# A change to a kernel

A Trainium2 kernel in Tile. Each change is traced through the code before it is run; then its result is given, and at the end why.

## The kernel

This version passes the check below.

~~~python
import math
from contextlib import ExitStack
import numpy as np
import concourse.bass as bass
import concourse.tile as tile
from concourse import mybir
from concourse.masks import make_identity
from concourse._compat import with_exitstack
F32 = mybir.dt.float32
BF16 = mybir.dt.bfloat16
U32 = mybir.dt.uint32
AF = mybir.ActivationFunctionType
ALU = mybir.AluOpType
AX = mybir.AxisListType
PSUM = bass.MemoryType.PSUM
P = 128
BANK = 512
LN_EPS = 1e-5
TINY = 1e-15
MAXNORM = float(np.float32(1.0 - 1e-3))
ZMAX = float(np.float32(1.0 - 1e-5))
NEG_LN_UMIN = -math.log(1.0 - ZMAX * ZMAX)
DIST_MIN = 1e-13
SERIES_BELOW = 0.04
def spans(start, stop, step):
    return [(a, min(a + step, stop)) for a in range(start, stop, step)]
@with_exitstack
def gnn_stack(ctx: ExitStack, tc: tile.TileContext, t, out: bass.AP):
    nc = tc.nc
    N, D = t["x"].shape
    assert D == P
    NT = -(-N // P)
    NFULL = N // P
    rows = [min(P, N - i * P) for i in range(NT)]
    adj, adjT = t["adj"], t["adjT"]
    const = ctx.enter_context(tc.tile_pool(name="const", bufs=1))
    keep = ctx.enter_context(tc.tile_pool(name="keep", bufs=1))
    ident = const.tile([P, P], F32, name="ident")
    make_identity(nc, ident)
    def weight(name, k0=0):
        w = const.tile([P, D], F32, name=f"w_{name}_{k0}")
        nc.sync.dma_start(out=w, in_=t[name][k0:k0 + P, :])
        return w
    def column(name):
        c = const.tile([P, 1], F32, name=f"col_{name}")
        nc.sync.dma_start(out=c, in_=t[name].rearrange("(p o) -> p o", o=1))
        return c
    def across(name):
        n = t[name].shape[0]
        r = const.tile([P, n], F32, name=f"row_{name}")
        nc.gpsimd.dma_start(out=r, in_=t[name].partition_broadcast(P))
        return r
    x = keep.tile([P, NT, D], F32, name="x")
    nc.vector.memset(x[:, NT - 1, :], 0.0)
    if NFULL:
        nc.sync.dma_start(out=x[:, :NFULL, :], in_=t["x"][:NFULL * P, :].rearrange("(n p) d -> p n d", p=P))
    if NFULL < NT:
        nc.sync.dma_start(out=x[:rows[-1], NT - 1, :], in_=t["x"][NFULL * P:, :])
    def wide(v, n=D):
        return v[:, :, None].to_broadcast([v.shape[0], v.shape[1], n])
    def over_tiles(r, n=NT, p=P):
        return r[:p, None, :].to_broadcast([p, n, r.shape[1]])
    def groups():
        g = [(a, b, P) for a, b in spans(0, NFULL, BANK // D)]
        if NFULL < NT:
            g.append((NFULL, NT, rows[-1]))
        return g
    class Values:
        def __init__(self, pool, tag):
            self.pool, self.tag, self.n = pool, tag, 0
        def new(self, like=None):
            self.n += 1
            shape = [P, NT] if like is None else list(like.shape)
            return self.pool.tile(shape, F32, name=f"{self.tag}{self.n}")
        def tt(self, a, b, op):
            o = self.new(a)
            nc.vector.tensor_tensor(o, a, b, op=op)
            return o
        def mul(self, a, b):
            return self.tt(a, b, ALU.mult)
        def add(self, a, b):
            return self.tt(a, b, ALU.add)
        def ts(self, a, s1, op0, s2=None, op1=ALU.bypass):
            o = self.new(a)
            nc.vector.tensor_scalar(o, a, s1, s2, op0=op0, op1=op1)
            return o
        def act(self, a, func, **kw):
            o = self.new(a)
            nc.scalar.activation(o, a, func, **kw)
            return o
        def recip(self, a):
            o = self.new(a)
            nc.vector.reciprocal(o, a)
            return o
        def sqrt(self, a):
            s = self.act(a, AF.Sqrt)
            q = self.mul(a, self.recip(s))
            return self.ts(self.add(s, q), 0.5, ALU.mult)
        def norm(self, sq):
            return self.sqrt(self.ts(sq, TINY * TINY, ALU.max))
        def shrink(self, n):
            return self.ts(self.recip(self.ts(n, TINY, ALU.max)), MAXNORM, ALU.mult, 1.0, ALU.min)
        def artanh_over(self, z):
            zc = self.ts(z, ZMAX, ALU.min)
            q = self.recip(self.ts(zc, -1.0, ALU.mult, 1.0, ALU.add))
            q = self.mul(self.ts(zc, 1.0, ALU.add), q)
            a = self.ts(self.act(q, AF.Ln), 0.5, ALU.mult)
            f = self.mul(a, self.recip(z))
            s = self.mul(z, z)
            p = self.ts(s, 1.0 / 9.0, ALU.mult, 1.0 / 7.0, ALU.add)
            for c in (1.0 / 5.0, 1.0 / 3.0, 1.0):
                p = self.ts(self.mul(p, s), c, ALU.add)
            m = self.ts(s, SERIES_BELOW, ALU.is_lt)
            nc.vector.copy_predicated(f, m.bitcast(U32), p)
            return f
        def rowsum(self, src):
            o = self.new()
            nc.vector.tensor_reduce(o, src, AX.X, ALU.add)
            return o
    def scaled(dst, src, v):
        nc.vector.tensor_tensor(dst, src, wide(v), op=ALU.mult)
    def layernorm(dst, src, tmp, V):
        mu = V.ts(V.rowsum(src), 1.0 / D, ALU.mult)
        nc.vector.tensor_tensor(dst, src, wide(mu), op=ALU.subtract)
        nc.scalar.activation(tmp, dst, AF.Square)
        sd = V.sqrt(V.ts(V.rowsum(tmp), 1.0 / D, ALU.mult, LN_EPS, ALU.add))
        scaled(dst, dst, V.recip(sd))
    def affine(dst, g, b):
        nc.vector.tensor_tensor(dst, dst, over_tiles(g), op=ALU.mult)
        nc.vector.tensor_tensor(dst, dst, over_tiles(b), op=ALU.add)
    def transposed(dst, src, psum):
        for n, (a, b, r) in enumerate(groups()):
            ps = psum.tile([P, BANK], F32, name="ps")
            for i in range(a, b):
                nc.tensor.transpose(ps[:, (i - a) * P:(i - a) * P + r], src[:r, i, :], ident[:r, :r])
            w = (b - a - 1) * P + r
            (nc.scalar.copy if n % 2 else nc.vector.tensor_copy)(dst[:, a * P:a * P + w], ps[:, :w])
    def linear_T(dst, w, src, psum, bias=None):
        for a, b in spans(0, N, BANK):
            ps = psum.tile([P, BANK], F32, name="ps")
            nc.tensor.matmul(ps[:, :b - a], w, src[:, a:b], start=True, stop=True)
            if bias is None:
                nc.vector.tensor_copy(dst[:, a:b], ps[:, :b - a])
            else:
                nc.scalar.activation(dst[:, a:b], ps[:, :b - a], AF.Identity, bias=bias)
    def linear_rows(dst, terms, psum, bias=None):
        nc.vector.memset(dst[:, NT - 1, :], 0.0)
        for a, b, r in groups():
            ps = psum.tile([P, BANK // D, D], F32, name="ps")
            for i in range(a, b):
                for k, (src, w) in enumerate(terms):
                    nc.tensor.matmul(ps[:r, i - a, :], src[:, i * P:i * P + r], w,
                                     start=k == 0, stop=k == len(terms) - 1)
            if bias is None:
                nc.vector.tensor_copy(dst[:r, a:b, :], ps[:r, :b - a, :])
            else:
                nc.vector.tensor_tensor(dst[:r, a:b, :], ps[:r, :b - a, :], over_tiles(bias, b - a, r), op=ALU.add)
    with ExitStack() as l0:
        wp = l0.enter_context(tc.tile_pool(name="l0", bufs=1))
        aggT = wp.tile([P, N], F32, name="aggT")
        xT = wp.tile([P, N], F32, name="xT")
        msg_s, msg_d = weight("L0_msg_wT", 0), weight("L0_msg_wT", P)
        upd_x, upd_a = weight("L0_upd_wT", 0), weight("L0_upd_wT", P)
        msg_b = column("L0_gnn_msg_b")
        upd_b, ln_w, ln_b = across("L0_gnn_upd_b"), across("L0_gnn_ln_w"), across("L0_gnn_ln_b")
        with ExitStack() as msg:
            mp = msg.enter_context(tc.tile_pool(name="msg", bufs=1))
            ap_ = msg.enter_context(tc.tile_pool(name="adjrows", bufs=2))
            gp = msg.enter_context(tc.tile_pool(name="gelu", bufs=3))
            psum = msg.enter_context(tc.tile_pool(name="ps_l0", bufs=2, space=PSUM))
            pbc = msg.enter_context(tc.tile_pool(name="ps_bc", bufs=2, space=PSUM))
            RG = 32
            sel = mp.tile([3 * RG, RG], BF16, name="sel")
            nc.vector.tensor_add(sel, ident[:3 * RG, 0:RG], ident[:3 * RG, RG:2 * RG])
            nc.vector.tensor_add(sel, sel, ident[:3 * RG, 2 * RG:3 * RG])
            sT = mp.tile([P, N], F32, name="sT")
            dT = mp.tile([P, N], F32, name="dT")
            transposed(xT, x, psum)
            linear_T(sT, msg_s, xT, psum, bias=msg_b)
            linear_T(dT, msg_d, xT, psum)
            HALF = -(-N // 2)
            halves = spans(0, N, HALF)
            part = mp.tile([P, N, len(halves)], F32, name="part")
            for g0 in range(0, N, RG):
                r0 = min(g0, N - RG)
                a = ap_.tile([3 * RG, N], F32, name="a")
                for k in range(3):
                    nc.sync.dma_start(out=a[k * RG:(k + 1) * RG, :], in_=adj[r0:r0 + RG, :])
                s = ap_.tile([3 * RG, N], BF16, name="s")
                nc.gpsimd.tensor_copy(s, a)
                for n in (2 * RG, RG):
                    nc.gpsimd.tensor_tensor(a[:n, :], a[:n, :], s[:n, :], op=ALU.subtract)
                    nc.gpsimd.tensor_copy(s[:n, :], a[:n, :])
                for i in range(g0, min(g0 + RG, N)):
                    one = sel[:, i - r0:i - r0 + 1].to_broadcast([3 * RG, P])
                    g = gp.tile([P, N], F32, name="g")
                    nc.scalar.activation(g, dT, AF.Gelu, bias=sT[:, i:i + 1])
                    for h, (b0, b1) in enumerate(halves):
                        bc = pbc.tile([P, HALF], F32, name="bc")
                        for c0, c1 in spans(b0, b1, BANK):
                            nc.tensor.matmul(bc[:, c0 - b0:c1 - b0], one, s[:, c0:c1], start=True, stop=True)
                        nc.vector.scalar_tensor_tensor(
                            g[:, b0:b1], g[:, b0:b1], 1.0, bc[:, :b1 - b0], op0=ALU.mult, op1=ALU.mult,
                            accum_out=part[:, i, h:h + 1])
            nc.vector.tensor_add(aggT, part[:, :, 0], part[:, :, 1])
        with ExitStack() as upd:
            rp = upd.enter_context(tc.tile_pool(name="upd", bufs=1))
            psum = upd.enter_context(tc.tile_pool(name="ps_upd", bufs=4, space=PSUM))
            V = Values(rp, "v0_")
            h = rp.tile([P, NT, D], F32, name="h")
            tmp = rp.tile([P, NT, D], F32, name="tmp")
            linear_rows(h, [(xT, upd_x), (aggT, upd_a)], psum, bias=upd_b)
            nc.scalar.activation(h, h, AF.Gelu)
            nc.vector.tensor_add(h, h, x)
            layernorm(h, h, tmp, V)
            affine(h, ln_w, ln_b)
            nc.vector.tensor_add(x, x, h)
            layernorm(x, x, tmp, V)
    with ExitStack() as l1:
        wp = l1.enter_context(tc.tile_pool(name="l1", bufs=1))
        stream = l1.enter_context(tc.tile_pool(name="adj1", bufs=3))
        xT = wp.tile([P, N], F32, name="xT")
        qT = wp.tile([P, N], F32, name="qT")
        kT = wp.tile([P, N], F32, name="kT")
        aggT = wp.tile([P, N], F32, name="aggT")
        mrow = wp.tile([P, NT, D], F32, name="mrow")
        w_msg, w_q, w_k = weight("L1_gnn_W_msg"), weight("L1_gnn_W_q"), weight("L1_gnn_W_k")
        upd_x, upd_a = weight("L1_gnn_W_upd", 0), weight("L1_gnn_W_upd", P)
        msg_bc, msg_br = column("L1_gnn_b_msg"), across("L1_gnn_b_msg")
        gate_b = across("L1_gnn_gate_bias")
        upd_b, gamma, beta = across("L1_gnn_b_upd"), across("L1_gnn_ln_gamma"), across("L1_gnn_ln_beta")
        with ExitStack() as pre:
            pp = pre.enter_context(tc.tile_pool(name="pre1", bufs=1))
            psum = pre.enter_context(tc.tile_pool(name="ps_pre1", bufs=4, space=PSUM))
            mT = pp.tile([P, N], F32, name="mT")
            transposed(xT, x, psum)
            linear_T(mT, w_msg, xT, psum, bias=msg_bc)
            linear_T(qT, w_q, mT, psum)
            linear_T(kT, w_k, mT, psum)
            linear_rows(mrow, [(xT, w_msg)], psum, bias=msg_br)
        with ExitStack() as att:
            gp = att.enter_context(tc.tile_pool(name="gates", bufs=2))
            pacc = att.enter_context(tc.tile_pool(name="ps_agg1", bufs=1, space=PSUM))
            plog = att.enter_context(tc.tile_pool(name="ps_log", bufs=2, space=PSUM))
            acc = pacc.tile([P, N], F32, name="acc")
            for j, r in enumerate(rows):
                at = stream.tile([P, N], F32, name="at")
                nc.sync.dma_start(out=at[:r, :], in_=adjT[j * P:j * P + r, :])
                w = gp.tile([P, N], F32, name="w")
                for a, b in spans(0, N, BANK):
                    lg = plog.tile([P, BANK], F32, name="lg")
                    nc.tensor.matmul(lg[:r, :b - a], kT[:, j * P:j * P + r], qT[:, a:b], start=True, stop=True)
                    nc.scalar.activation(w[:r, a:b], lg[:r, :b - a], AF.Sigmoid, bias=gate_b[:r, :],
                                         scale=1.0 / math.sqrt(D))
                nc.vector.tensor_mul(w[:r, :], w[:r, :], at[:r, :])
                nc.vector.tensor_mul(w[:r, :], w[:r, :], at[:r, :])
                for a, b in spans(0, N, BANK):
                    nc.tensor.matmul(acc[:, a:b], mrow[:r, j, :], w[:r, a:b], start=j == 0, stop=j == NT - 1)
            for a, b in spans(0, N, BANK):
                nc.vector.tensor_copy(aggT[:, a:b], acc[:, a:b])
        with ExitStack() as upd:
            rp = upd.enter_context(tc.tile_pool(name="upd1", bufs=1))
            psum = upd.enter_context(tc.tile_pool(name="ps_upd1", bufs=4, space=PSUM))
            V = Values(rp, "v1_")
            h = rp.tile([P, NT, D], F32, name="h")
            tmp = rp.tile([P, NT, D], F32, name="tmp")
            linear_rows(h, [(xT, upd_x), (aggT, upd_a)], psum, bias=upd_b)
            nc.vector.tensor_relu(h, h)
            layernorm(h, h, tmp, V)
            affine(h, gamma, beta)
            nc.vector.tensor_add(x, x, h)
            layernorm(x, x, tmp, V)
    with ExitStack() as l2:
        wp = l2.enter_context(tc.tile_pool(name="l2", bufs=1))
        V = Values(wp, "v2_")
        h = wp.tile([P, NT, D], F32, name="h")
        w_T, bias = weight("L2_WT"), across("L2_gnn_b")
        att_l, att_r, att_b = across("L2_gnn_att_wl"), across("L2_gnn_att_wr"), across("L2_gnn_att_b")
        def mobius_add(dst, a, y, sumv, aa, yy, tmp):
            nc.vector.tensor_tensor(sumv, a, y, op=ALU.add)
            nc.scalar.activation(tmp, sumv, AF.Square)
            ss = V.rowsum(tmp)
            ba = V.ts(aa, -1.0, ALU.mult, 1.0, ALU.add)
            by = V.ts(yy, -1.0, ALU.mult, 1.0, ALU.add)
            den = V.add(ss, V.mul(ba, by))
            rden = V.recip(V.ts(den, TINY, ALU.max))
            scaled(tmp, a, V.mul(ss, rden))
            scaled(dst, sumv, V.mul(ba, rden))
            nc.vector.tensor_add(dst, dst, tmp)
        with ExitStack() as pre:
            pp = pre.enter_context(tc.tile_pool(name="pre2", bufs=1))
            psum = pre.enter_context(tc.tile_pool(name="ps_pre2", bufs=4, space=PSUM))
            xT = pp.tile([P, N], F32, name="xT")
            u = pp.tile([P, NT, D], F32, name="u")
            tmp = pp.tile([P, NT, D], F32, name="tmp")
            sv = pp.tile([P, NT, D], F32, name="sv")
            yb = pp.tile([P, NT, D], F32, name="yb")
            def squares(src):
                nc.scalar.activation(tmp, src, AF.Square)
                return V.rowsum(tmp)
            transposed(xT, x, psum)
            n0 = V.norm(squares(x))
            s0 = V.shrink(n0)
            xn = V.ts(V.mul(n0, s0), TINY, ALU.max)
            linear_rows(u, [(xT, w_T)], psum)
            scaled(u, u, s0)
            q = squares(u)
            mxn = V.norm(q)
            th = V.act(V.mul(mxn, V.artanh_over(xn)), AF.Tanh)
            k1 = V.mul(V.mul(th, V.recip(mxn)), V.shrink(th))
            scaled(u, u, k1)
            uu = V.mul(q, V.mul(k1, k1))
            bsq = pp.tile([P, D], F32, name="bsq")
            nc.scalar.activation(bsq, bias, AF.Square)
            bs = V.new(bias[:, 0:1])
            nc.vector.tensor_reduce(bs, bsq, AX.X, ALU.add)
            bn = V.norm(bs)
            bth = V.act(bn, AF.Tanh)
            bk = V.mul(V.mul(bth, V.recip(bn)), V.shrink(bth))
            by = pp.tile([P, D], F32, name="by")
            nc.vector.tensor_scalar(by, bias, bk, None, op0=ALU.mult)
            nc.vector.tensor_copy(yb, over_tiles(by))
            mobius_add(h, u, yb, sv, uu, squares(yb), tmp)
            scaled(h, h, V.shrink(V.norm(squares(h))))
            x2 = squares(h)
            bv = V.ts(x2, -1.0, ALU.mult, 1.0, ALU.add)
            lnb = V.act(bv, AF.Ln)
            f = V.artanh_over(V.norm(x2))
            score = []
            for w in (att_l, att_r):
                nc.vector.tensor_tensor(tmp, h, over_tiles(w), op=ALU.mult)
                score.append(V.mul(f, V.rowsum(tmp)))
            sl = V.ts(score[0], att_b, ALU.add)
            sr = score[1]
        VT = wp.tile([P, N], F32, name="VT")
        MT = wp.tile([2, N], F32, name="MT")
        with ExitStack() as att:
            ap2 = att.enter_context(tc.tile_pool(name="pairs1", bufs=1))
            hT = ap2.tile([P, N], F32, name="hT")
            bB = ap2.tile([P, N], F32, name="bB")
            lnB = ap2.tile([P, N], F32, name="lnB")
            slB = ap2.tile([P, N], F32, name="slB")
            aux = [ap2.tile([2, N], F32, name=f"aux{k}") for k in range(2)]
            xz = ap2.tile([P, NT, 2], F32, name="xz")
            oz = ap2.tile([P, 2], F32, name="oz")
            nc.vector.memset(xz, 0.0)
            nc.vector.tensor_copy(xz[:, :, 0], x2)
            nc.vector.memset(oz[:, 0:1], 0.0)
            nc.vector.memset(oz[:, 1:2], 1.0)
            with tc.tile_pool(name="ps_tr2", bufs=4, space=PSUM) as psum:
                transposed(hT, h, psum)
                pair = [ap2.tile([P, NT, 2], F32, name=f"pair{k}") for k in range(2)]
                for k in range(2):
                    nc.vector.memset(pair[k], 1.0)
                    nc.vector.tensor_scalar(pair[k][:, :, k], x2, -0.5, None, op0=ALU.mult)
                jobs = [(dst, P, lambda i, r, v=v: v[:r, i:i + 1].to_broadcast([r, P]))
                        for dst, v in ((bB, bv), (lnB, lnb), (slB, sl))]
                jobs += [(aux[k], 2, lambda i, r, k=k: pair[k][:r, i, :]) for k in range(2)]
                for dst, m, src in jobs:
                    for n, (a, b, r) in enumerate(groups()):
                        ps = psum.tile([P, BANK], F32, name="ps")
                        for i in range(a, b):
                            nc.tensor.transpose(ps[:m, (i - a) * P:(i - a) * P + r], src(i, r), ident[:r, :r])
                        w = (b - a - 1) * P + r
                        (nc.scalar.copy if n % 2 else nc.vector.tensor_copy)(dst[:, a * P:a * P + w], ps[:m, :w])
            CW = -(-N // 3)
            ep = att.enter_context(tc.tile_pool(name="pairs", bufs=2))
            stream = att.enter_context(tc.tile_pool(name="adj2", bufs=3))
            pacc = att.enter_context(tc.tile_pool(name="ps_acc2", bufs=1, space=PSUM))
            pg = att.enter_context(tc.tile_pool(name="ps_g", bufs=2, space=PSUM))
            for c0, c1 in spans(0, N, CW):
                cw = c1 - c0
                accV = pacc.tile([P, CW], F32, name="accV")
                accM = pacc.tile([2, CW], F32, name="accM")
                for j, r in enumerate(rows):
                    j0 = j * P
                    at = stream.tile([P, CW], F32, name="at")[:r, :cw]
                    nc.sync.dma_start(out=at, in_=adjT[j0:j0 + r, c0:c1])
                    gram = pg.tile([P, CW], F32, name="gram")
                    for a, b in spans(0, cw, BANK):
                        nc.tensor.matmul(gram[:r, a:b], hT[:, j0:j0 + r], hT[:, c0 + a:c0 + b], start=True, stop=False)
                        nc.tensor.matmul(gram[:r, a:b], aux[0][:, j0:j0 + r], aux[1][:, c0 + a:c0 + b],
                                         start=False, stop=True)
                    def work(name):
                        return ep.tile([P, CW], F32, name=name)[:r, :cw]
                    dist, den, tq, y, e, v, s2, p = (
                        work(n) for n in ("dist", "den", "tq", "y", "e", "v", "s2", "p"))
                    nc.vector.tensor_scalar(dist, gram[:r, :cw], -2.0, DIST_MIN, op0=ALU.mult, op1=ALU.max)
                    nc.vector.scalar_tensor_tensor(den, bB[:r, c0:c1], bv[:r, j:j + 1], dist,
                                                   op0=ALU.mult, op1=ALU.add)
                    nc.gpsimd.tensor_mul(tq, dist, den)
                    nc.scalar.activation(y, tq, AF.Ln)
                    nc.scalar.activation(y, y, AF.Exp, scale=-0.5)
                    nc.scalar.activation(e, y, AF.Square)
                    nc.vector.tensor_mul(e, e, tq)
                    nc.vector.scalar_tensor_tensor(y, e, 3.0, y, op0=ALU.subtract, op1=ALU.mult)
                    nc.vector.scalar_tensor_tensor(dist, dist, -1.0, y, op0=ALU.mult, op1=ALU.mult)
                    nc.scalar.activation(s2, dist, AF.Square, scale=0.5)
                    nc.vector.tensor_scalar(e, dist, 2.0 * ZMAX, None, op0=ALU.min)
                    nc.scalar.activation(e, e, AF.Ln, bias=1.0, scale=0.5)
                    nc.scalar.activation(v, den, AF.Ln)
                    nc.vector.scalar_tensor_tensor(v, v, lnb[:r, j:j + 1], lnB[:r, c0:c1],
                                                   op0=ALU.subtract, op1=ALU.subtract)
                    nc.gpsimd.tensor_scalar(v, v, NEG_LN_UMIN, 0.0, op0=ALU.min, op1=ALU.max)
                    nc.vector.scalar_tensor_tensor(v, e, 2.0, v, op0=ALU.mult, op1=ALU.add)
                    nc.gpsimd.tensor_scalar(p, s2, 1.0 / 9.0, 1.0 / 7.0, op0=ALU.mult, op1=ALU.add)
                    nc.gpsimd.tensor_mul(p, p, s2)
                    nc.vector.scalar_tensor_tensor(p, p, 1.0 / 5.0, s2, op0=ALU.add, op1=ALU.mult)
                    nc.vector.scalar_tensor_tensor(p, p, 1.0 / 3.0, s2, op0=ALU.add, op1=ALU.mult)
                    nc.vector.scalar_tensor_tensor(p, p, 1.0, dist, op0=ALU.add, op1=ALU.mult)
                    nc.gpsimd.tensor_scalar(s2, s2, SERIES_BELOW, None, op0=ALU.is_lt)
                    nc.vector.copy_predicated(v, s2.bitcast(U32), p)
                    wt = tq
                    nc.scalar.activation(wt, slB[:r, c0:c1], AF.Sigmoid, bias=sr[:r, j:j + 1])
                    nc.gpsimd.tensor_mul(wt, wt, at)
                    nc.gpsimd.tensor_mul(wt, wt, y)
                    nc.vector.tensor_mul(wt, wt, v)
                    nc.vector.tensor_mul(den, den, wt)
                    for a, b in spans(0, cw, BANK):
                        nc.tensor.matmul(accV[:, a:b], h[:r, j, :], wt[:, a:b], start=j == 0, stop=j == NT - 1)
                        nc.tensor.matmul(accM[:, a:b], xz[:r, j, :], wt[:, a:b], start=j == 0, stop=False)
                        nc.tensor.matmul(accM[:, a:b], oz[:r, :], den[:, a:b], start=False, stop=j == NT - 1)
                for a, b in spans(0, cw, BANK):
                    nc.vector.tensor_copy(VT[:, c0 + a:c0 + b], accV[:, a:b])
                    nc.scalar.copy(MT[:, c0 + a:c0 + b], accM[:, a:b])
        with ExitStack() as fin:
            fp = fin.enter_context(tc.tile_pool(name="fin2", bufs=1))
            psum = fin.enter_context(tc.tile_pool(name="ps_fin2", bufs=3, space=PSUM))
            pm = fin.enter_context(tc.tile_pool(name="ps_m2", bufs=1, space=PSUM))
            u = fp.tile([P, NT, D], F32, name="u")
            tmp = fp.tile([P, NT, D], F32, name="tmp")
            sv = fp.tile([P, NT, D], F32, name="sv")
            nc.vector.memset(u[:, NT - 1, :], 0.0)
            sums = fp.tile([P, NT, 2], F32, name="sums")
            nc.vector.memset(sums, 0.0)
            ms = pm.tile([P, NT, 2], F32, name="ms")
            for a, b, r in groups():
                ps = psum.tile([P, BANK // D, D], F32, name="ps")
                for i in range(a, b):
                    nc.tensor.transpose(ps[:r, i - a, :], VT[:, i * P:i * P + r], ident)
                    nc.tensor.transpose(ms[:r, i, :], MT[:, i * P:i * P + r], ident[:2, :2])
                nc.vector.tensor_copy(u[:r, a:b, :], ps[:r, :b - a, :])
            for a, b, r in groups():
                nc.vector.tensor_copy(sums[:r, a:b, :], ms[:r, a:b, :])
            def squares(src):
                nc.scalar.activation(tmp, src, AF.Square)
                return V.rowsum(tmp)
            bX = V.mul(bv, sums[:, :, 0])
            kh = V.mul(V.ts(bv, 0.25, ALU.mult), V.add(bX, sums[:, :, 1]))
            kv = V.ts(V.mul(bv, bv), -0.25, ALU.mult)
            scaled(u, u, kv)
            scaled(tmp, h, kh)
            nc.vector.tensor_add(u, u, tmp)
            uu = squares(u)
            un = V.norm(uu)
            th = V.act(V.mul(un, V.recip(V.ts(bv, TINY, ALU.max))), AF.Tanh)
            k3 = V.mul(th, V.recip(un))
            scaled(u, u, k3)
            mobius_add(u, h, u, sv, x2, V.mul(uu, V.mul(k3, k3)), tmp)
            n = V.norm(squares(u))
            s = V.shrink(n)
            n = V.ts(V.mul(n, s), TINY, ALU.max)
            scaled(u, u, V.mul(s, V.artanh_over(n)))
            nc.vector.tensor_relu(u, u)
            n = V.norm(squares(u))
            th = V.act(n, AF.Tanh)
            scaled(u, u, V.mul(V.mul(th, V.recip(n)), V.shrink(th)))
            nc.vector.tensor_add(x, x, u)
            layernorm(x, x, tmp, V)
    with ExitStack() as l3:
        wp = l3.enter_context(tc.tile_pool(name="l3", bufs=1))
        held = l3.enter_context(tc.tile_pool(name="adj3", bufs=1))
        stream = l3.enter_context(tc.tile_pool(name="adj3s", bufs=2))
        pacc = l3.enter_context(tc.tile_pool(name="ps_acc3", bufs=1, space=PSUM))
        psum = l3.enter_context(tc.tile_pool(name="ps_l3", bufs=2, space=PSUM))
        w3, b3 = weight("L3_gnn_W"), across("L3_gnn_b")
        V = Values(wp, "v3_")
        nT = wp.tile([P, N], F32, name="nT")
        x1 = wp.tile([P, NT, D], F32, name="x1")
        tmp = wp.tile([P, NT, D], F32, name="tmp")
        HELD = min(NT, 10)
        kept = {}
        def neighbours(src, order):
            acc = pacc.tile([P, N], F32, name="acc")
            for n, j in enumerate(order):
                r = rows[j]
                if j in kept:
                    at = kept[j]
                else:
                    if j >= NT - HELD:
                        at = kept[j] = held.tile([P, N], F32, name=f"held{j}")
                    else:
                        at = stream.tile([P, N], F32, name="at")
                    nc.sync.dma_start(out=at[:r, :], in_=adjT[j * P:j * P + r, :])
                for a, b in spans(0, N, BANK):
                    nc.tensor.matmul(acc[:, a:b], src[:r, j, :], at[:r, a:b], start=n == 0, stop=n == NT - 1)
            for k, (a, b) in enumerate(spans(0, N, BANK)):
                (nc.scalar.copy if k % 2 else nc.vector.tensor_copy)(nT[:, a:b], acc[:, a:b])
        def swish(dst):
            linear_rows(dst, [(nT, w3)], psum, bias=b3)
            nc.scalar.activation(tmp, dst, AF.Sigmoid)
            nc.vector.tensor_mul(dst, dst, tmp)
        neighbours(x, range(NT))
        swish(x1)
        neighbours(x1, range(NT - 1, -1, -1))
        swish(x1)
        nc.vector.tensor_add(x, x, x1)
        layernorm(x, x, tmp, V)
        if NFULL:
            nc.sync.dma_start(out=out[:NFULL * P, :].rearrange("(n p) d -> p n d", p=P), in_=x[:, :NFULL, :])
        if NFULL < NT:
            nc.sync.dma_start(out=out[NFULL * P:, :], in_=x[:rows[-1], NT - 1, :])
_TRANSPOSED = {
    "adjT": "adj",
    "L0_msg_wT": "L0_gnn_msg_w",
    "L0_upd_wT": "L0_gnn_upd_w",
    "L2_WT": "L2_gnn_W",
}
_REPLACED = ("L0_gnn_msg_w", "L0_gnn_upd_w", "L2_gnn_W")
def kernel(**inputs):
    import concourse.bacc as bacc
    from concourse.bass_utils import run_bass_kernel_spmd
    laid = {k: np.ascontiguousarray(v) for k, v in inputs.items() if k not in _REPLACED}
    laid |= {k: np.ascontiguousarray(np.asarray(inputs[v]).T) for k, v in _TRANSPOSED.items()}
    nc = bacc.Bacc("TRN2", target_bir_lowering=False, num_devices=1)
    arrays, args = {}, {}
    for name, a in laid.items():
        arrays[f"in_{name}"] = a
        args[name] = nc.dram_tensor(f"in_{name}", a.shape, mybir.dt.from_np(a.dtype), kind="ExternalInput").ap()
    out = nc.dram_tensor("out_0", laid["x"].shape, F32, kind="ExternalOutput").ap()
    with tile.TileContext(nc) as tc:
        gnn_stack(tc, args, out)
    r = run_bass_kernel_spmd(nc, [arrays], core_ids=[0])
    return r.results[0]["out_0"]
~~~

## The check

Each version is built for the chip and then run in the instruction-level simulator with its race detector on. The run must end, and the outputs must be finite and agree with the reference within bounds. A version can fail by a data race, a semaphore race, a deadlock, NaN or inf, wrong values, a read of memory that it has not written, or a refusal by the build. The simulator fills memory that was never written with NaN and refuses most reads of bytes that still belong to an earlier tile. Tile gives a tile its slot at its first write; tiles of one tag take their slots in the order in which the code first writes them, while other ready work may be reordered; a deadlock over slots is found when the kernel is built.

## Change 1, to the kernel above

~~~diff
--- before.py
+++ after.py
@@ -155,24 +155,310 @@
                 nc.vector.tensor_copy(dst[:r, a:b, :], ps[:r, :b - a, :])
             else:
                 nc.vector.tensor_tensor(dst[:r, a:b, :], ps[:r, :b - a, :], over_tiles(bias, b - a, r), op=ALU.add)
+    NB = 24
+    JB = -(-N // NB)
+    NFB = N // JB
+    CAP, RG = 4, P // 4
+    NC = P // RG
+    OV = 24
+    EDGE = float(P)
     with ExitStack() as l0:
         wp = l0.enter_context(tc.tile_pool(name="l0", bufs=1))
         aggT = wp.tile([P, N], F32, name="aggT")
-        xT = wp.tile([P, N], F32, name="xT")
         msg_s, msg_d = weight("L0_msg_wT", 0), weight("L0_msg_wT", P)
         upd_x, upd_a = weight("L0_upd_wT", 0), weight("L0_upd_wT", P)
-        msg_b = column("L0_gnn_msg_b")
+        msg_b, msg_br = column("L0_gnn_msg_b"), across("L0_gnn_msg_b")
         upd_b, ln_w, ln_b = across("L0_gnn_upd_b"), across("L0_gnn_ln_w"), across("L0_gnn_ln_b")
+        bad_n = wp.tile([1, 1], mybir.dt.int32, name="bad_n")
         with ExitStack() as msg:
             mp = msg.enter_context(tc.tile_pool(name="msg", bufs=1))
+            dram = msg.enter_context(tc.tile_pool(name="tables", bufs=1, space=bass.MemoryType.DRAM))
+            d_tab = dram.tile([NB * JB, D], F32, name="d_tab")
+            s_tab = dram.tile([NT * P, D], F32, name="s_tab")
+            s3_tab = dram.tile([NT, 3, RG, NC, D], BF16, name="s3_tab")
+            tri = mp.tile([JB, JB + 1], BF16, name="tri")
+            trif = mp.tile([JB, JB + 1], F32, name="trif")
+            nc.vector.memset(trif, 1.0)
+            nc.gpsimd.affine_select(
+                out=trif[:, :JB], in_=trif[:, :JB], compare_op=ALU.is_gt, fill=0.0, base=0,
+                pattern=[[1, JB]], channel_multiplier=-1)
+            nc.vector.scalar_tensor_tensor(
+                trif[:, :JB], ident[:JB, :JB], EDGE, trif[:, :JB], op0=ALU.mult, op1=ALU.add)
+            nc.vector.tensor_copy(tri, trif)
+            same = mp.tile([3 * RG, CAP, RG], BF16, name="same")
+            for q in range(3):
+                eye = ident[q * RG:(q + 1) * RG, q * RG:(q + 1) * RG]
+                nc.vector.tensor_copy(same[q * RG:(q + 1) * RG, :, :],
+                                      eye[:, None, :].to_broadcast([RG, CAP, RG]))
+            own = mp.tile([P, RG], F32, name="own")
+            nc.vector.tensor_add(own, ident[:, 0:RG], ident[:, RG:2 * RG])
+            nc.vector.tensor_add(own, own, ident[:, 2 * RG:3 * RG])
+            nc.vector.tensor_add(own, own, ident[:, 3 * RG:4 * RG])
+            d3 = [mp.tile([JB, NB, D], BF16, name=f"d3_{q}") for q in range(3)]
+            bad = mp.tile([P, NT], F32, name="bad")
+            with ExitStack() as pre:
+                pp = pre.enter_context(tc.tile_pool(name="pre0", bufs=1))
+                psum = pre.enter_context(tc.tile_pool(name="ps_pre0", bufs=4, space=PSUM))
+                xT = pp.tile([P, N], F32, name="xT")
+                s = pp.tile([P, NT, D], F32, name="s")
+                d = pp.tile([JB, NB, D], F32, name="d")
+                transposed(xT, x, psum)
+                linear_rows(s, [(xT, msg_s)], psum, bias=msg_br)
+                nc.vector.memset(d[:, NB - 1, :], 0.0)
+                blocks = [(a, b, JB) for a, b in spans(0, NFB, BANK // D)]
+                if NFB < NB:
+                    blocks.append((NFB, NB, N - NFB * JB))
+                for n, (a, b, r) in enumerate(blocks):
+                    ps = psum.tile([P, BANK // D, D], F32, name="ps")
+                    for i in range(a, b):
+                        nc.tensor.matmul(ps[:r, i - a, :], xT[:, i * JB:i * JB + r], msg_d, start=True, stop=True)
+                    (nc.scalar.copy if n % 2 else nc.vector.tensor_copy)(d[:r, a:b, :], ps[:r, :b - a, :])
+                nc.sync.dma_start(out=d_tab.rearrange("(b p) d -> p b d", p=JB), in_=d)
+                nc.sync.dma_start(out=s_tab.rearrange("(n p) d -> p n d", p=P), in_=s)
+                s_q = [pp.tile([P, NT, D], BF16, name=f"s_q{q}") for q in range(3)]
+                for v, parts in ((d, d3), (s, s_q)):
+                    for q, part in enumerate(parts):
+                        nc.scalar.copy(part, v)
+                        if q < 2:
+                            nc.vector.tensor_tensor(v, v, part, op=ALU.subtract)
+                for q in range(3):
+                    for c in range(NC):
+                        nc.sync.dma_start(out=s3_tab[:, q, :, c, :].rearrange("t i d -> i t d"),
+                                          in_=s_q[q][c * RG:(c + 1) * RG, :, :])
+            HB = NB // 3
+            PB = BANK // P
+            lp = msg.enter_context(tc.tile_pool(name="load", bufs=2))
+            ap_ = msg.enter_context(tc.tile_pool(name="rowsof", bufs=4))
+            mk = msg.enter_context(tc.tile_pool(name="masks", bufs=3))
+            sl_ = msg.enter_context(tc.tile_pool(name="third", bufs=4))
+            sp = msg.enter_context(tc.tile_pool(name="rest", bufs=1))
+            gp = msg.enter_context(tc.tile_pool(name="fetch", bufs=5))
+            vp = msg.enter_context(tc.tile_pool(name="values", bufs=3))
+            ep = msg.enter_context(tc.tile_pool(name="slots", bufs=6))
+            wp_ = msg.enter_context(tc.tile_pool(name="weights", bufs=3))
+            p_misc = msg.enter_context(tc.tile_pool(name="ps_misc", bufs=2, space=PSUM))
+            p_slot = msg.enter_context(tc.tile_pool(name="ps_slot", bufs=3, space=PSUM))
+            p_wt = msg.enter_context(tc.tile_pool(name="ps_wt", bufs=2, space=PSUM))
+            p_out = msg.enter_context(tc.tile_pool(name="ps_out", bufs=1, space=PSUM))
+            class Rows:
+                def __init__(self, t):
+                    self.t, self.r0, self.r = t, t * P, rows[t]
+                    third = range(NB // HB)
+                    self.at, self.mask, self.rk, self.S = ([None for _ in third] for _ in range(4))
+                    self.rem, self.parts, self.ps = {}, {}, {}
+                    self.ar, self.far, self.ix = {}, {}, {}
+                def when(self):
+                    base = (self.t - 1) * NB
+                    yield base - HB - 2, self.load_s
+                    for h in range(NB // HB):
+                        b = base + h * HB
+                        yield b - 2 * HB + 3, lambda h=h: self.load(h)
+                        yield b, lambda h=h: self.find(h)
+                        yield b + 1, lambda h=h: self.rank(h)
+                        yield b + 2, lambda h=h: self.keep_rank(h)
+                        for k in range(CAP):
+                            yield b + 3 + k // 2, lambda h=h, k=k: self.slot(h, k)
+                        yield b + 3, lambda h=h: self.last_part(h)
+                        for n in range(2):
+                            m = 2 * h + n
+                            yield b - 4 + 3 * n, lambda m=m: self.load_row(m)
+                            yield b + 4 + 2 * n, lambda m=m: self.rank_row(m)
+                            yield b + 5 + 2 * n, lambda m=m: self.past(m)
+                            yield b + 6 + 2 * n, lambda m=m: self.largest_of(m)
+                    b = base + NB + 3
+                    yield b, self.largest
+                    for n in range(OV // 8):
+                        yield b - 1 + n * 2, lambda n=n: self.start_far(n)
+                        yield b + 1 + n * 2, lambda n=n: self.fetch(n)
+                    yield b + 2 + 2 * (OV // 8), self.check
+                    b = base + 2 * NB + 6
+                    for n in range(OV // 8):
+                        yield b + n * 5, lambda n=n: self.far_gelu(n)
+                        for k in range(0, 8, 2):
+                            yield b + n * 5 + 1 + k // 2, lambda n=n, k=k: self.far_sum(n, k, k + 2)
+                    yield b + 5 * (OV // 8) + 1, self.turn
+                    yield b + 5 * (OV // 8) + 2, self.close
+                def load_s(self):
+                    self.s3 = vp.tile([3 * RG, NC, D], BF16, name="s3")
+                    nc.sync.dma_start(out=self.s3, in_=s3_tab[self.t].rearrange("q i c d -> (q i) c d"))
+                def load(self, h):
+                    r0, r = self.r0, self.r
+                    a = self.at[h] = lp.tile([JB, HB, P], F32, name="at")
+                    b0, b1 = h * HB, min((h + 1) * HB, NFB)
+                    if r < P:
+                        nc.vector.memset(a, 0.0)
+                    elif b1 < (h + 1) * HB:
+                        nc.vector.memset(a[:, HB - 1, :], 0.0)
+                    nc.sync.dma_start(
+                        out=a[:, :b1 - b0, :r],
+                        in_=adjT[b0 * JB:b1 * JB, r0:r0 + r].rearrange("(b p) i -> p b i", p=JB))
+                    if b1 < (h + 1) * HB:
+                        nc.sync.dma_start(out=a[:N - NFB * JB, HB - 1, :r], in_=adjT[NFB * JB:, r0:r0 + r])
+                def find(self, h):
+                    a = self.at[h]
+                    self.mask[h] = mk.tile([JB, HB, P], BF16, name="mask")
+                    nc.vector.tensor_scalar(self.mask[h], a, 0.0, None, op0=ALU.not_equal)
+                    self.parts[h] = [sl_.tile([JB, HB, P], BF16, name=f"part{q}") for q in range(3)]
+                    nc.scalar.copy(self.parts[h][0], a)
+                def rank(self, h):
+                    self.ps[h] = []
+                    for c in range(0, HB, PB):
+                        ps = p_misc.tile([P, PB, P], F32, name="ps")
+                        nc.tensor.matmul(ps[:JB], tri[:, :JB], self.mask[h][:, c:c + PB, :], start=True, stop=True)
+                        self.ps[h].append(ps)
+                    rem = self.rem[h] = lp.tile([JB, HB, P], F32, name="rem")
+                    nc.vector.tensor_tensor(rem, self.at[h], self.parts[h][0], op=ALU.subtract)
+                def keep_rank(self, h):
+                    rk = self.rk[h] = sp.tile([JB, HB, P], BF16, name="rk")
+                    for n, ps in enumerate(self.ps[h]):
+                        nc.scalar.copy(rk[:, n * PB:(n + 1) * PB, :], ps[:JB])
+                    nc.scalar.copy(self.parts[h][1], self.rem[h])
+                def slot(self, h, k):
+                    if k == 0:
+                        self.S[h] = sl_.tile([JB, HB, NC, CAP, RG], BF16, name="S")
+                    nc.vector.tensor_scalar(
+                        self.S[h][:, :, :, k, :], self.rk[h].rearrange("p b (c i) -> p b c i", c=NC), EDGE + k, None,
+                        op0=ALU.is_equal)
+                def last_part(self, h):
+                    nc.vector.tensor_tensor(self.parts[h][2], self.rem[h], self.parts[h][1], op=ALU.subtract)
+                def load_row(self, m):
+                    n_in = min((m + 1) * PB * JB, N) - m * PB * JB
+                    ar = self.ar[m] = ap_.tile([P, PB, JB], F32, name="ar")
+                    if self.r < P or n_in < PB * JB:
+                        nc.vector.memset(ar, 0.0)
+                    nc.sync.dma_start(out=ar.rearrange("p b j -> p (b j)")[:self.r, :n_in],
+                                      in_=adj[self.r0:self.r0 + self.r, m * PB * JB:m * PB * JB + n_in])
+                def rank_row(self, m):
+                    ps = self.ps[m, "row"] = p_misc.tile([P, PB, P], F32, name="ps")
+                    for b in range(m * PB, (m + 1) * PB):
+                        nc.tensor.matmul(ps[:, b % PB, :JB + 1], self.mask[b // HB][:, b % HB, :], tri,
+                                         start=True, stop=True)
+                def past(self, m):
+                    if m == 0:
+                        self.o = sp.tile([P, NB, JB], F32, name="o")
+                        self.cand = vp.tile([P, NB, 8], F32, name="cand")
+                        self.count = vp.tile([P, NB], F32, name="count")
+                    ps, b = self.ps[m, "row"], slice(m * PB, (m + 1) * PB)
+                    nc.vector.scalar_tensor_tensor(self.o[:, b, :], ps[:, :, :JB], EDGE + CAP, self.ar[m],
+                                                   op0=ALU.is_ge, op1=ALU.mult)
+                    nc.vector.tensor_scalar(self.count[:, b], ps[:, :, JB], -float(CAP), 0.0,
+                                            op0=ALU.add, op1=ALU.max)
+                def largest_of(self, m):
+                    for b in range(m * PB, (m + 1) * PB):
+                        nc.vector.max(self.cand[:, b, :], self.o[:, b, :])
+                def largest(self):
+                    c = self.cand.rearrange("p g e -> p (g e)")
+                    self.v = vp.tile([P, OV], F32, name="v")
+                    for e in range(0, OV, 8):
+                        nc.vector.max(self.v[:, e:e + 8], c)
+                        if e + 8 < OV:
+                            nc.vector.match_replace(c, self.v[:, e:e + 8], c, 0.0)
+                def check(self):
+                    some = vp.tile([P, OV], F32, name="some")
+                    twin = vp.tile([P, OV], F32, name="twin")
+                    n = vp.tile([P, 3], F32, name="n")
+                    nc.vector.tensor_scalar(some, self.v, 0.0, None, op0=ALU.is_gt)
+                    nc.vector.tensor_tensor(twin[:, 1:], self.v[:, 1:], self.v[:, :OV - 1], op=ALU.is_equal)
+                    nc.vector.tensor_tensor(twin[:, 1:], twin[:, 1:], some[:, 1:], op=ALU.mult)
+                    nc.vector.tensor_reduce(n[:, 0:1], some, AX.X, ALU.add)
+                    nc.vector.tensor_reduce(n[:, 1:2], twin[:, 1:], AX.X, ALU.add)
+                    nc.vector.tensor_reduce(n[:, 2:3], self.count, AX.X, ALU.add)
+                    nc.vector.tensor_tensor(n[:, 2:3], n[:, 2:3], n[:, 0:1], op=ALU.subtract)
+                    nc.vector.tensor_tensor(bad[:, self.t:self.t + 1], n[:, 2:3], n[:, 1:2], op=ALU.add)
+                def start_far(self, n):
+                    g = self.far[n] = gp.tile([P, 8, D], F32, name="far")
+                    nc.sync.dma_start(
+                        out=g, in_=s_tab[self.r0:self.r0 + P, :][:, None, :].to_broadcast([P, 8, D]))
+                def fetch(self, n):
+                    ix = gp.tile([P, 8], U32, name="ix")
+                    nc.vector.max_index(ix, self.v[:, n * 8:n * 8 + 8], self.o.rearrange("p b j -> p (b j)"))
+                    for k in range(8):
+                        nc.gpsimd.indirect_dma_start(
+                            out=self.far[n][:, k, :], out_offset=None, in_=d_tab[:, :],
+                            in_offset=bass.IndirectOffsetOnAxis(ap=ix[:, k:k + 1], axis=0),
+                            compute_op=ALU.add)
+                def far_gelu(self, n):
+                    nc.scalar.activation(self.far[n], self.far[n], AF.Gelu)
+                def far_sum(self, n, k0, k1):
+                    for k in range(k0, k1):
+                        w = self.v[:, n * 8 + k:n * 8 + k + 1]
+                        nc.vector.scalar_tensor_tensor(
+                            self.agg, self.far[n][:, k, :], w, self.agg, op0=ALU.mult, op1=ALU.add)
+                def turn(self):
+                    self.ps_t = p_misc.tile([P, PB, P], F32, name="ps")
+                    nc.tensor.transpose(self.ps_t[:, 0, :], self.agg, ident)
+                def close(self):
+                    nc.scalar.copy(aggT[:, self.r0:self.r0 + self.r], self.ps_t[:, 0, :self.r])
+                def pick(self, b):
+                    h, n = divmod(b, HB)
+                    sl = p_slot.tile([P, NC, D], F32, name="sl")
+                    nc.tensor.matmul(sl, same, self.s3, start=True, stop=False)
+                    if b % 2 == 0:
+                        self.wt = p_wt.tile([P, 2, NC, RG], F32, name="wt")
+                    for c in range(NC):
+                        S = self.S[h][:, n, c, :, :]
+                        for q in range(3):
+                            nc.tensor.matmul(sl[:, c, :], S, d3[q][:, b, :], start=False,
+                                             stop=c == NC - 1 and q == 2)
+                        for q in range(3):
+                            nc.tensor.matmul(self.wt[:, b % 2, c, :], S, self.parts[h][q][:, n, c * RG:(c + 1) * RG],
+                                             start=q == 0, stop=q == 2)
+                    return sl
+                def add_up(self, b, g, W):
+                    if b == 0:
+                        self.acc = p_out.tile([P, D], F32, name="acc")
+                    for c in range(NC):
+                        nc.tensor.matmul(self.acc[c * RG:(c + 1) * RG, :], W[:, b % 2, c, :], g[:, c, :],
+                                         start=b == 0, stop=b == NB - 1)
+                    if b == NB - 1:
+                        self.agg = vp.tile([P, D], F32, name="agg")
+                        nc.scalar.copy(self.agg, self.acc)
+            LAG = 3
+            R = [Rows(i) for i in range(NT)]
+            steps = sorted(((g, n, step) for n, (g, step) in enumerate(x for v in R for x in v.when())),
+                           key=lambda x: x[:2])
+            with tc.manual_schedule():
+                late = []
+                for block in range(NT * NB):
+                    i, b = divmod(block, NB)
+                    if b % 2 == 0:
+                        W = wp_.tile([P, 2, NC, RG], F32, name="W")
+                    while steps and steps[0][0] < block:
+                        steps.pop(0)[2]()
+                    sl = R[i].pick(b)
+                    while steps and steps[0][0] == block:
+                        steps.pop(0)[2]()
+                    g = ep.tile([P, NC, D], F32, name="g")
+                    nc.scalar.activation(g, sl, AF.Gelu)
+                    if b % 2:
+                        nc.vector.tensor_tensor(
+                            W, R[i].wt, own[:, None, None, :].to_broadcast([P, 2, NC, RG]), op=ALU.mult)
+                    late.append((R[i], b, g, W))
+                    if len(late) > LAG:
+                        v, *job = late.pop(0)
+                        v.add_up(*job)
+                for v, *job in late:
+                    v.add_up(*job)
+                for _, _, step in steps:
+                    step()
+            most = vp.tile([P, 1], F32, name="most")
+            ones = vp.tile([P, 1], F32, name="ones")
+            nc.vector.memset(ones, 1.0)
+            nc.vector.tensor_reduce(most, bad, AX.X, ALU.add)
+            ps = p_misc.tile([P, BANK // P, P], F32, name="ps")
+            nc.tensor.matmul(ps[:1, 0, :1], ones, most, start=True, stop=True)
+            nc.vector.tensor_copy(bad_n, ps[:1, 0, :1])
+        n_bad = nc.values_load(bad_n[0:1, 0:1])
+        with tc.If(n_bad > 0), ExitStack() as msg:
+            mp = msg.enter_context(tc.tile_pool(name="all", bufs=1))
             ap_ = msg.enter_context(tc.tile_pool(name="adjrows", bufs=2))
             gp = msg.enter_context(tc.tile_pool(name="gelu", bufs=3))
             psum = msg.enter_context(tc.tile_pool(name="ps_l0", bufs=2, space=PSUM))
             pbc = msg.enter_context(tc.tile_pool(name="ps_bc", bufs=2, space=PSUM))
-            RG = 32
             sel = mp.tile([3 * RG, RG], BF16, name="sel")
             nc.vector.tensor_add(sel, ident[:3 * RG, 0:RG], ident[:3 * RG, RG:2 * RG])
             nc.vector.tensor_add(sel, sel, ident[:3 * RG, 2 * RG:3 * RG])
+            xT = mp.tile([P, N], F32, name="xT")
             sT = mp.tile([P, N], F32, name="sT")
             dT = mp.tile([P, N], F32, name="dT")
             transposed(xT, x, psum)
@@ -203,6 +489,9 @@
                             g[:, b0:b1], g[:, b0:b1], 1.0, bc[:, :b1 - b0], op0=ALU.mult, op1=ALU.mult,
                             accum_out=part[:, i, h:h + 1])
             nc.vector.tensor_add(aggT, part[:, :, 0], part[:, :, 1])
+        xT = l0.enter_context(tc.tile_pool(name="l0x", bufs=1)).tile([P, N], F32, name="xT")
+        with tc.tile_pool(name="ps_xT", bufs=4, space=PSUM) as psum:
+            transposed(xT, x, psum)
         with ExitStack() as upd:
             rp = upd.enter_context(tc.tile_pool(name="upd", bufs=1))
             psum = upd.enter_context(tc.tile_pool(name="ps_upd", bufs=4, space=PSUM))
~~~

### Trace

1. Hunks in order.
   - New constants: NB=24, JB=ceil(N/24), CAP=4, RG=32, NC=4, OV=24, EDGE=128.
   - `xT` leaves pool l0, and `msg_br` and `bad_n` arrive.
   - Table building: `tri`, `same`, `own`, `d3`, DRAM tables `d_tab`, `s_tab`, `s3_tab`, with a `pre0` scope.
   - New pools: `load` 2, `rowsof` 4, `masks` 3, `third` 4, `rest` 1, `fetch` 5, `values` 3, `slots` 6, `weights` 3, and four PSUM pools.
   - Class `Rows` with a step calendar, run inside `tc.manual_schedule()`.
   - `bad_n` is loaded, and the old dense path moves under `tc.If`.
   - `xT` is rebuilt in pool `l0x` before the update.

2. Shapes. N is not printed. The old `acc` plus two `lg` banks allow at most 3072, and `ps[:, b % PB, :JB + 1]` needs JB+1 <= 128. With N=2708 as a working size: JB=113, NFB=23, last block 109 rows, NT=22, last row tile 20. `d[:, NB - 1, :]` is zeroed before its 109 rows are written, and `linear_rows` zeroes the last tile of `s`. All rows that reach `d_tab` and `s_tab` are therefore written.

3. Does the rank survive bf16? `tri[p, j]` is 1 for j>p and 128 on the diagonal, so a marked element gives 128 plus its predecessors, at most 128+112=240. Integers up to 256 are exact in bf16. Unmarked elements stay below 128. `EDGE + k` selects exactly one j per slot, and column JB gives the block count.

4. PSUM groups. In `sl`, `same` x `s3` starts the full 512-column bank, and the later d3 matmuls use `start=False` over the same partitions, so they add. In `wt`, each (b%2, c) group starts only after its predecessor finished. The Trainium skill's PSUM page says a start clears bits, not data, so finished columns stand. In `acc`, the four outputs start at partitions 0, 32, 64 and 96, and clearing is per quadrant, so the four open groups do not disturb one another. Banks: 2+3+2+1=8, exactly the eight there are, with the `pre0` pool closed beforehand.

5. Values. `sl` row (k,i) holds s_i + d_j for the k-th neighbour. `own` keeps i==i' from `wt`. An empty slot has weight 0. Overflow entries come from `o`, whose flat index b*JB+j equals the `d_tab` row. Equal values or a shortage raise `bad`. The arithmetic holds.

6. SBUF at N=2708, per partition, roughly: x 11264, const 14000, aggT 10832, msg 19600, load 16384, rowsof 7232, masks 6144, third 57344, rest 12896, fetch 21000, values 8500, slots 12288, weights 3072. About 200600 bytes against roughly 213000 usable, so there is more than 5 KiB of room.

7. Calendar, with base=(t-1)*24 and b=base+8h. `at` is first written at b-13, b-5, b+3, and its last read is `rank` at b+1; two slots suffice. `parts` are written at b and read by `pick` up to b+31. The fifth `find` comes at b+32, after that block's `pick`. `S` starts at b+3, and its fifth at b+35. `mask` is last read at b+6, and its fourth arrives at b+24. `ar` is written at b-4 and read at b+5, and its fifth is at b+12. Those rotations close.

8. `p_misc`, two slots: `rank` takes both at b+1 and `keep_rank` empties them at b+2. `rank_row` at b+4 and b+6 is emptied at b+5 and b+7. `turn` at base+70 is emptied at base+71, before the `rank` at base+73. No overlap beyond two.

9. `rest` has `bufs=1`. `rk` is written at b+2 and read by `slot` at b+3 and b+4; the next is at b+10, so it closes. `o` needs its own count: it is first written by `past(0)`, yielded at `b + 5 + 2 * n` with h=0, n=0, hence base+5. Its later readers are `largest_of`, up to base+24, and `max_index` in `fetch`. With `b = base + NB + 3`, `fetch(n)` falls at base+28, base+30 and base+32.

10. When is the next tile's `o` first written? For t+1 the base is 24 larger, so `past(0)` runs at base+29. For t=0 (base=-24) the order is: block 4 `fetch(0)` of tile 0, block 5 `past(0)` of tile 1, block 6 `fetch(1)` of tile 0, block 8 `fetch(2)` of tile 0. The write at block 5 needs the only `o` slot, which tile 0 gives up only after the `max_index` of blocks 6 and 8.

11. Can another queue resolve that? Both sides are VectorE: `nc.vector.scalar_tensor_tensor(self.o[:, b, :], ...)` and `nc.vector.max_index(ix, self.v[...], self.o...)`. The Trainium skill's PSUM page describes the VectorE queue as strict FIFO. If the code's order is kept under `tc.manual_schedule()`, the write waits for a release that sits behind it in its own queue. Ordinary scheduling could lift the ready `max_index` ahead, because it needs only `v` and the old `o`. The calendar is written for a fixed order, but the body of `manual_schedule` is not printed.

12. `far`, five slots: the sixth write is `start_far(2)` of t+1 at base+54, while the first slot is read by `far_sum` up to base+58. Here the waiter is a DMA on the sync queue and the readers are ScalarE and VectorE. The row loads queued behind it are needed about nine blocks after issue, so this delays without closing a cycle. `v` (written base+27, read to base+68, fourth at base+99) and `agg` (50, 70, 122) fit three slots.

13. W and `acc`: W is written on odd blocks, and `add_up` lags three blocks. The even-block job therefore runs after its W is filled, and three W slots cover the lag. The next `acc` start follows the copy to `agg` in order.

14. Fallback and tail: `bad_n` sits in l0 and outlives `msg`. `aggT` is written in full by the `close` calls, and the dense path rewrites it if taken. `xT` is written by `transposed` before `linear_rows` reads it. Nothing is stale.

15. Weighing: arithmetic, banks, space and initialisation hold. The slot rotation of `o` does not: tile 1's first write precedes tile 0's last two reads, on one in-order engine with one slot. With N above 128 this occurs for every N, and it would be met while the kernel is built. The remaining doubt is whether the manual schedule may move `max_index` forward. The forecast is a deadlock over the `o` slot.

Verdict before the run: it deadlocks (chance of passing: 22 in 100).

### Result

The version deadlocked.

~~~text
DeadlockException: Deadlock detected!
Tile o_730 (needed by I-733, InstTensorScalarPtr from kernel.py::342) is waiting for a slot of tag 'o' (without tag= or offset=, a tile's tag is its name) of pool 'rest' (bufs=1); all of that tag's slots are held by o_354.
Tile at_1038 (needed by I-1039, InstDMACopy from kernel.py::292) is waiting for a slot of tag 'at' (without tag= or offset=, a tile's tag is its name) of pool 'load' (bufs=2); all of that tag's slots are held by at_449, at_621.
If the tiles on a line above must be live at the same time, raise bufs= for their tag or give some of them another tag.
  line 820, in kernel: with tile.TileContext(nc) as tc:
~~~

## Trying a fix

Step 10 found this fault, and step 11 its VectorE order. `o_354` is tile 0's `o`, held in the one slot of pool 'rest' (bufs=1); `o_730` is tile 1's, wanted by I-733 in `past(0)`. The `at_1038` wait is likely a consequence: `rank` sits behind I-733. All `max_index` reads must precede that write.

~~~diff
--- before.py
+++ after.py
@@ -354,4 +354,7 @@
                         if e + 8 < OV:
                             nc.vector.match_replace(c, self.v[:, e:e + 8], c, 0.0)
+                    for n in range(OV // 8):
+                        ix = self.ix[n] = gp.tile([P, 8], U32, name="ix")
+                        nc.vector.max_index(ix, self.v[:, n * 8:n * 8 + 8], self.o.rearrange("p b j -> p (b j)"))
                 def check(self):
                     some = vp.tile([P, OV], F32, name="some")
@@ -371,6 +374,5 @@
                         out=g, in_=s_tab[self.r0:self.r0 + P, :][:, None, :].to_broadcast([P, 8, D]))
                 def fetch(self, n):
-                    ix = gp.tile([P, 8], U32, name="ix")
-                    nc.vector.max_index(ix, self.v[:, n * 8:n * 8 + 8], self.o.rearrange("p b j -> p (b j)"))
+                    ix = self.ix[n]
                     for k in range(8):
                         nc.gpsimd.indirect_dma_start(
~~~

The three index reads move to `largest` at base+27, two blocks before the next `past(0)` at base+29, so `o` needs one slot and no bytes are added. Three `ix` tiles are now written together; with five slots, the next row tile's third, at base+51, needs the first, which `fetch(0)` reads at base+28. The other rotations recount without a cycle. What remains is a fault in values or races that the build failure hid. Chance of passing: 80 in 100.

The patched version passed the check.

The run confirms that with the `max_index` reads in `largest` the build completes and the outputs are in bounds; it was not run on a chip. The patch cures the fault for the check and keeps `bufs=1` and the whole change. It gives up only the spacing of the index reads: all three now stand together at base+27, and the `ix` tiles wait one, three and five blocks for their `fetch`, where each was written in its own `fetch` before. No other place showed a need for mending.

## Why change 1 failed

A new tile of a tag with one slot waits for the last read of the tile before it, and an engine that keeps the code's order cannot reach a read placed after that write. The kept order comes from `tc.manual_schedule()`, which the change brought in; the failed build shows that it does not lift the later read forward. Before the change this layer had no `o` tile and no hand-written calendar, and ordinary scheduling ordered its work.

On a chip. The build stops while the instructions are being ordered, so no program exists and nothing reaches a chip.

The trace in hindsight. Steps 9 to 11 decided it, and they hold. Step 3 says that `EDGE + k` selects exactly one j per slot; it selects at most one, because an empty slot selects none, as step 5 allows for.

Step 11 rested on the unprinted body of `manual_schedule`; the first result settles that it did not move the later `max_index` forward. Step 2 used an assumed N. Step 12's sixth `far` write, at base+54 against a last read at base+58, is the same in the patched version, which was built and passed: that wait closes no cycle, as the step said. The arithmetic of step 5, the banks of step 4 and the space of step 6 are borne out by the same pass, as far as the check tests them.

To carry over. In a hand-ordered schedule with software-pipelined tiles, compare for each tag the block of the (`bufs`+1)-th first write with the block of the oldest tile's last read. If both are on the same engine, the read must come first in the code's order, unless another of that tag's slots is no longer held by then. If they are on different engines, a later read is only a wait, unless the queues and the other waits lead from that read back to the write.
